# A change to a kernel

A Trainium2 kernel in raw Bass. Each change is traced through the code before it is run; then its result is given, and at the end why.

## The inputs

From the reference program:

~~~python
kernel_name = 'mk_prb_d1_jaxref_r8_938b06'
~~~

The reference program's inputs, by name, type and shape:

~~~text
L0_attn_x: float32 [16, 256, 128]
L0_attn_ln1_w: float32 [128]
L0_attn_ln1_b: float32 [128]
L0_attn_Wqk: float32 [32, 128]
L0_attn_bqk: float32 [32]
L0_attn_Wv: float32 [256, 128]
L0_attn_bv: float32 [256]
L0_attn_Wg: float32 [256, 128]
L0_attn_bg: float32 [256]
L0_attn_Wo: float32 [128, 256]
L0_attn_bo: float32 [128]
L0_attn_ln2_w: float32 [128]
L0_attn_ln2_b: float32 [128]
L0_attn_gamma: float32 [4, 32]
L0_attn_beta: float32 [4, 32]
L0_attn_pos_emb: float32 [65]
L0_ffn_W_r: float32 [128, 128]
L0_ffn_W_k: float32 [128, 128]
L0_ffn_W_v: float32 [128, 128]
L0_ffn_mu_r: float32 [128]
L0_ffn_mu_k: float32 [128]
~~~

## The kernel

This version passes the check below. Parts that the changes do not touch are left out, as marked.

~~~python
from contextlib import ExitStack
import concourse.bass as bass
from concourse import mybir
ALU = mybir.AluOpType
# ... lines 5 to 11 stand in the diff
QK = 32
E = 256
EC = E // P
GROUP = 64
HG = P // GROUP
UNIT = 512
# ... lines 18 to 30 stand in the diff
    assert x.shape[1] == SEQ and tokens % UNIT == 0 and units % 2 == 0 and units >= 4
    x_units = x.rearrange("(u b) (t p) d -> u p (b t) d", b=NB, p=P)
    out_units = out.rearrange("(u b) (t p) d -> u p (b t) d", b=NB, p=P)
    scratch = nc.dram_tensor("bias_rows", (GROUP, P), F32, kind="Internal").ap()
    with ExitStack() as ctx:
        def sb(name, shape, dt=F32):
            return ctx.enter_context(nc.sbuf_tensor(name, shape, dt))
        def sem(name):
            return ctx.enter_context(nc.semaphore(name))
        w = sb("w", [P, W_ALL])
# ... lines 41 to 55 stand in the diff
        posb = sb("posb", [2 * MAX_REL + 1, GROUP])
        biasrow = sb("biasrow", [GROUP, P])
        bias = sb("bias", [P, GROUP])
        heads = sb("heads", [P, 4 * QK])
# ... lines 60 to 66 stand in the diff
        pbias = sb("pbias", [P, EC + 1])
        X = [sb(f"X{p}", [P, NT, D]) for p in range(2)]
        st = sb("st", [P, NT, 6])
        mv = sb("mv", [P, NT, 2])
        var = sb("var", [P, 2, NT])
        rstd = sb("rstd", [P, 2, NT])
        shift1 = sb("shift1", [P, NT])
        xn = sb("xn", [P, NT, D])
        xa = sb("xa", [P, NT, D])
        xnT = sb("xnT", [P, NB, SEQ + 1])
# ... lines 77 to 82 left out
        kact = sb("kact", [P, UNIT])
        rt = sb("rt", [P, UNIT])
# ... lines 85 to 88 left out
        Z = sb("Z", [P, NB, SEQ])
# ... lines 90 to 105 left out
        ps = ctx.enter_context(nc.psum_tensor("ps", [P, 8, 512], F32))
        ident = cst[:, C_ID:C_ID + P]
        rope = cst[:, C_ROPE:C_ROPE + SEQ]
        p_lk = p_kv = p_qk = ps[:, 0, :]
        p_heads = p_k = ps[:, 1, :]
        p_r = p_o = ps[:, 2, :]
        p_att = p_v = ps[:, 3:5, :]
        p_scores = p_ffn = ps[:, 5, :]
        p_xn, p_xa = ps[:, 6, :], ps[:, 7, :]
        p_posrow = ps[0:GROUP, 3, 0:P]
        p_g = ps[:, 6:8, :]
        w_loaded, vec_loaded, cst_loaded = sem("w_loaded"), sem("vec_loaded"), sem("cst_loaded")
        brow_loaded, ln2_loaded, pos_loaded = sem("brow_loaded"), sem("ln2_loaded"), sem("pos_loaded")
# ... lines 119 to 127 stand in the diff
        xaT_done = sem("xaT_done")
        xhi_ready, xlo_ready, xnT_ready = sem("xhi_ready"), sem("xlo_ready"), sem("xnT_ready")
        step_ready, mix_ready = sem("step_ready"), sem("mix_ready")
        qk_done, s_ready, Z_ready = sem("qk_done"), sem("s_ready"), sem("Z_ready")
        heads_done, lk_done = sem("heads_done"), sem("lk_done")
        heads_ready, lk_ready = sem("heads_ready"), sem("lk_ready")
        g_done, g_ready, v_done, v_ready = sem("g_done"), sem("g_ready"), sem("v_done"), sem("v_ready")
        scores_done, a1_ready, a2_ready = sem("scores_done"), sem("a1_ready"), sem("a2_ready")
        k_done, kr_ready, kact_ready = sem("k_done"), sem("kr_ready"), sem("kact_ready")
        r_done, rt_ready = sem("r_done"), sem("rt_ready")
        ffnv_done, ffn_ready, xb_ready, rest_ready = (
            sem("ffnv_done"), sem("ffn_ready"), sem("xb_ready"), sem("rest_ready"))
        kv_done, kvh_ready, kv_ready = sem("kv_done"), sem("kvh_ready"), sem("kv_ready")
        lq_ready = sem("lq_ready")
        att_done, gated_ready, o_done = sem("att_done"), sem("gated_ready"), sem("o_done")
        stats3_ready, aggr3_ready, var3_ready, rstd3_ready, o1_ready, y_ready = (
            sem("stats3_ready"), sem("aggr3_ready"), sem("var3_ready"), sem("rstd3_ready"),
            sem("o1_ready"), sem("y_ready"))
        block = ctx.enter_context(nc.Block())
        def later(u):
            return not isinstance(u, int) or u > 0
        def pipeline(eng, first, slot, last=None):
            first()
            slot(0, 0, True)
            with eng.Fori(0, units // 2 - 1) as j:
                slot(j, 1, True)
                slot(j + 1, 0, True)
            slot(units // 2 - 1, 1, False)
            if last:
                last()
        def following(i, p):
            return (i, 1) if p == 0 else (i + 1, 0)
# ... lines 160 to 166 stand in the diff
            sp.wait_ge(biasrow_stored, 16)
            skewed = bass.AP(scratch.tensor, GROUP - 1, [[P - 1, GROUP], [1, GROUP]])
            for h in range(HG):
                sp.dma_start(bias[h * GROUP:(h + 1) * GROUP, :], skewed).then_inc(bias_loaded, 16)
            def slot(i, p, load):
                u = i * 2 + p
                if load:
                    sp.wait_ge(xa_ready, u + 1)
                    sp.wait_ge(xn_ready, u + 1)
                    sp.wait_ge(xb_ready, u + 1)
                    sp.dma_start(X[p][:], x_units[u + 2]).then_inc(x_loaded[p], 16)
                sp.wait_ge(y_ready, NT * (u + 1))
                sp.dma_start(out_units[u], Y[:]).then_inc(y_stored, 16)
            slot(0, 0, True)
            with sp.Fori(0, units // 2 - 2) as j:
                slot(j, 1, True)
                slot(j + 1, 0, True)
            slot(units // 2 - 2, 1, True)
            slot(units // 2 - 1, 0, False)
            slot(units // 2 - 1, 1, False)
            sp.wait_ge(y_stored, 16 * units)
# ... lines 188 to 194 stand in the diff
            pool.wait_ge(setup_pool, 3 + NB)
            def rstds(n):
                pool.wait_ge(var_ready, 2 * (n + 1))
                if later(n):
                    pool.wait_ge(xa_ready, n)
# ... lines 200 to 215 stand in the diff
                if later(u):
# ... lines 217 to 228 stand in the diff
                pool.wait_ge(Z_ready, u + 1)
                pool.wait_ge(heads_ready, 4 * (u + 1))
                pool.tensor_tensor(lqs[QK:2 * QK, :], hd[0:QK, :], lqs[0:QK, :].bitcast(F32),
                                   ALU.subtract).then_inc(lq_ready, 1)
                pool.wait_ge(lq_ready, u + 1)
                pool.wait_ge(ln2_loaded, 32)
                pool.wait_ge(x_loaded[p], 16 * (i + 1))
                if later(u):
                    pool.wait_ge(rest_ready, u)
                pool.tensor_tensor(xb[:], X[p][:], ln2b[:].unsqueeze(1).to_broadcast([P, NT, D]),
                                   ALU.add).then_inc(xb_ready, 1)
                if later(u):
                    rstd3s(u - 1)
                pool.wait_ge(kr_ready, u + 1)
                if later(u):
                    pool.wait_ge(ffnv_done, u)
                pool.tensor_tensor(kact[:], kr[:], kr[:], ALU.mult).then_inc(kact_ready, 1)
                pool.wait_ge(ffn_ready, u + 1)
                pool.wait_ge(xb_ready, u + 1)
                if later(u):
                    pool.wait_ge(y_ready, NT * u)
                pool.tensor_tensor(rest[:], ffn[:], xb[:].rearrange("p t d -> p (t d)"),
                                   ALU.add).then_inc(rest_ready, 1)
            def rstd3s(n):
                pool.wait_ge(var3_ready, n + 1)
                if later(n):
                    pool.wait_ge(y_ready, NT * n)
                pool.tensor_tensor(rstd3[:], var3[:], mhalf[:, 0, :], ALU.pow).then_inc(rstd3_ready, 1)
            def last():
                rstd3s(units - 1)
# ... lines 259 to 308 stand in the diff
                for t in range(NT):
                    dve.bn_stats(st[:, t, :], X[p][:, t, :]).then_inc(stats_ready, 1)
            def variances(n):
# ... lines 312 to 314 left out
                dve.tensor_scalar(var[:, 0, :], mv[:, :, 1], EPS, None, ALU.add
                                  ).then_inc(var_ready, 1)
                dve.tensor_scalar(var[:, 1, :], mv[:, :, 1], 1.0 + EPS, EPS * EPS, ALU.mult, ALU.add
                                  ).then_inc(var_ready, 1)
            def shift(n):
                dve.wait_ge(rstd_ready, n + 1)
                if later(n):
                    dve.wait_ge(xn_ready, n)
                dve.scalar_tensor_tensor(out=shift1[:], in0=mv[:, :, 0], scalar=-1.0,
# ... lines 324 to 331 stand in the diff
                                             rstd[:, 1, t:t + 1], ALU.subtract, ALU.mult)
                last.then_inc(xa_ready, 1)
            def low_part(n):
                dve.wait_ge(xhi_ready, n + 1)
                if later(n):
                    dve.wait_ge(v_done, 2 * n)
                dve.tensor_tensor(xlo[:], p_xa, xhi[:].bitcast(F32), ALU.subtract
                                  ).then_inc(xlo_ready, 1)
            def mix(dst, mu):
                dve.scalar_tensor_tensor(out=dst[:], in0=step[:], scalar=vec[:, mu:mu + 1],
                                         in1=xnT[:, :, 0:SEQ], op0=ALU.mult, op1=ALU.add
                                         ).then_inc(mix_ready, 1)
            def linear_keys(n):
                dve.wait_ge(lk_done, n + 1)
                if later(n):
                    dve.wait_ge(kv_done, n)
                dve.tensor_copy(lk[:].rearrange("p t d -> p (t d)"), p_lk[:, 0:NT * QK]
                                ).then_inc(lk_ready, 1)
            def low_kv(n):
                for b in range(NB):
                    if later(n):
                        dve.wait_ge(att_done, EC * n)
                    dve.wait_ge(kvh_ready, NB * n + b + 1)
                    dve.scalar_tensor_tensor(out=kvs[2 * QK:3 * QK, b, :],
                                             in0=p_kv[2 * b * QK:(2 * b + 1) * QK, 0:E],
                                             scalar=1.0 / SEQ, in1=kvs[0:QK, b, :].bitcast(F32),
                                             op0=ALU.mult, op1=ALU.subtract).then_inc(kv_ready, 1)
            def gate(p, n):
                for c in range(EC):
                    dve.wait_ge(g_ready, EC * n + c + 1)
                    if later(n):
                        dve.wait_ge(o_done, n)
                    dve.wait_ge(att_done, EC * n + c + 1)
                    dve.tensor_tensor(gated[:, c, :], p_att[:, c, :], g[p][:, c, :], ALU.mult
                                      ).then_inc(gated_ready, 1)
            def out_norm(n):
                dve.wait_ge(o_done, n + 1)
                for t in range(NT):
                    dve.bn_stats(st2[:, t, :], p_o[:, t * D:(t + 1) * D]).then_inc(stats3_ready, 1)
            def out_variances(n):
# ... lines 372 to 374 left out
                dve.tensor_scalar(var3[:], mv2[:, :, 1], EPS, None, ALU.add).then_inc(var3_ready, 1)
                for t in range(NT):
                    dve.scalar_tensor_tensor(out=o1[:, t, :], in0=p_o[:, t * D:(t + 1) * D],
                                             scalar=mv2[:, t, 0:1], in1=ln2w[:],
                                             op0=ALU.subtract, op1=ALU.mult).then_inc(o1_ready, 1)
            def output(n):
                dve.wait_ge(o1_ready, NT * (n + 1))
                dve.wait_ge(rest_ready, n + 1)
                if later(n):
                    dve.wait_ge(y_stored, 16 * n)
                dve.wait_ge(rstd3_ready, n + 1)
                for t in range(NT):
                    dve.scalar_tensor_tensor(out=Y[:, t, :], in0=o1[:, t, :],
                                             scalar=rstd3[:, t:t + 1], in1=rest[:, t * D:(t + 1) * D],
                                             op0=ALU.mult, op1=ALU.add).then_inc(y_ready, 1)
            def first():
# ... lines 391 to 404 stand in the diff
                    gate(1 - p, u - 1)
                if more:
                    ni, np_ = following(i, p)
                    stats(ni, np_, u + 1)
                if more:
                    dve.wait_ge(stats_ready, NT * (u + 2))
                if later(u):
                    dve.wait_ge(r_done, u)
# ... lines 413 to 427 left out
                dve.scalar_tensor_tensor(out=a1[:], scalar=1.0 / GROUP,
# ... lines 429 to 431 left out
                                         op0=ALU.mult, op1=ALU.add).then_inc(a1_ready, 1)
                linear_keys(u)
                if later(u):
                    dve.wait_ge(att_done, EC * u)
                dve.wait_ge(a1_ready, u + 1)
                for h in range(HG):
                    at = slice(h * GROUP, (h + 1) * GROUP)
                    dve.scalar_tensor_tensor(out=a2[at, :, at], in0=a1[at, :, :], scalar=0.0,
                                             in1=a1[at, :, :], op0=ALU.max, op1=ALU.mult
                                             ).then_inc(a2_ready, 1)
                if more:
                    norm_twice(np_, u + 1)
                if later(u):
                    output(u - 1)
# ... lines 446 to 451 stand in the diff
                dve.wait_ge(ffnv_done, u + 1)
                dve.scalar_tensor_tensor(out=ffn[:], in0=rt[:], scalar=1.0, in1=p_ffn,
# ... lines 454 to 460 stand in the diff
                output(n)
            pipeline(dve, first, slot, last)
        @block.scalar
        def _(act):
            act.dma_start(cst[:], consts).then_inc(cst_loaded, 16)
            act.dma_start(vec[:], vectors).then_inc(vec_loaded, 16)
            act.dma_start(pos[:], pos_emb.unsqueeze(1)).then_inc(pos_loaded, 16)
            act.dma_start(brow[:, 0:E], bv.unsqueeze(0).to_broadcast([P, E])).then_inc(brow_loaded, 16)
            act.dma_start(brow[:, E:E + D], bo.unsqueeze(0).to_broadcast([P, D])).then_inc(brow_loaded, 16)
            act.dma_start(ln2w[:], ln2_w.unsqueeze(0).to_broadcast([P, D])).then_inc(ln2_loaded, 16)
# ... lines 471 to 476 stand in the diff
                    act.wait_ge(xT_done, n)
                for t in range(NT):
# ... lines 479 to 494 stand in the diff
                if later(n):
                    act.wait_ge(Z_ready, n)
                act.activation(s[:], p_qk[0:2 * QK, :], ACT.Silu, bias=pbias[0:2 * QK, EC:EC + 1]
                               ).then_inc(s_ready, 1)
            def silu_gate(p, n):
                for c in range(EC):
                    act.wait_ge(g_done, EC * n + c + 1)
                    if c == 0 and later(n) and later(n - 1):
                        act.wait_ge(gated_ready, EC * (n - 1))
                    act.activation(g[p][:, c, :], p_g[:, c, :], ACT.Silu, bias=pbias[:, c:c + 1]
                                   ).then_inc(g_ready, 1)
            def move_heads(n):
                act.wait_ge(heads_done, n + 1)
                if later(n):
                    act.wait_ge(att_done, EC * n)
                act.activation(hd[:], p_heads, ACT.Identity).then_inc(heads_ready, 1)
                act.activation(k[QK:2 * QK, :], p_heads[2 * QK:3 * QK, :], ACT.Identity).then_inc(heads_ready, 1)
                for r in (0, 2):
                    act.activation(lqs[r * QK:(r + 1) * QK, :], p_heads[0:QK, :], ACT.Identity
                                   ).then_inc(heads_ready, 1)
            def silu_values(n):
                for h in range(2):
                    act.wait_ge(v_done, 2 * n + h + 1)
                    if later(n):
                        act.wait_ge(att_done, 2 * n)
# ... lines 520 to 530 stand in the diff
            def slot(i, p, more):
                u = i * 2 + p
                if more:
                    ni, np_ = following(i, p)
                    act.wait_ge(x_loaded[np_], 16 * (ni + 1))
                    norm(np_, u + 1)
                act.wait_ge(k_done, u + 1)
# ... lines 538 to 556 stand in the diff
                    silu_values(u + 1)
# ... lines 558 to 577 stand in the diff
                if later(n):
                    pe.wait_ge(g_ready, EC * n)
                pe.wait_ge(xa_ready, n + 1)
# ... lines 581 to 590 stand in the diff
                pe.matmul(dst, wlo[:, at:at + P], xhi[:], start=False, stop=False)
                return pe.matmul(dst, whi[:, at:at + P], xlo[:], start=False, stop=True)
            def project_qk(n):
                pe.wait_ge(xlo_ready, n + 1)
                if later(n):
# ... lines 596 to 602 stand in the diff
                if later(n):
                    pe.wait_ge(kr_ready, n)
                pe.wait_ge(Z_ready, n + 1)
                pe.matmul(p_heads, heads[:], Z[:].rearrange("p b n -> p (b n)"), start=True, stop=True
                          ).then_inc(heads_done, 1)
            def project_values(n):
                if later(n):
# ... lines 610 to 616 stand in the diff
                        dst = p_v[:, h, t * E:(t + 1) * E]
                        pe.matmul(dst, xhi[:, x], whi[:, wv], start=False, stop=False,
                                  skip_group_check=True)
                        pe.matmul(dst, xhi[:, x], wlo[:, wv], start=False, stop=False,
                                  skip_group_check=True)
                        last = pe.matmul(dst, xlo[:, x], whi[:, wv], start=False, stop=True,
                                         skip_group_check=True)
                    last.then_inc(v_done, 1)
            def linear_keys(n):
                for t in range(NT):
# ... lines 627 to 646 stand in the diff
                for t in range(NT):
                    for h in range(HG):
                        x = slice(t * P + h * GROUP, t * P + (h + 1) * GROUP)
                        last = pe.matmul(p_scores[h * GROUP:(h + 1) * GROUP,
# ... lines 651 to 667 stand in the diff
                    for b in range(NB):
                        for r in (2 * b, 2 * b + 1):
# ... lines 670 to 690 stand in the diff
                    for b in range(NB):
                        last = pe.matmul(p_att[:, c, b * SEQ:(b + 1) * SEQ],
                                         kvs[:, b, c * P:(c + 1) * P],
# ... lines 694 to 703 stand in the diff
                    for c in range(EC):
                        last = pe.matmul(p_o[:, tile(t)], gated[:, c, tile(t)],
# ... lines 706 to 714 stand in the diff
    half = QK // 2
    c = np.zeros((P, C_ALL), np.float32)
    c[:, C_ID:C_ID + P] = np.eye(P)
    inv = np.float32(10000.0) ** (-np.arange(half, dtype=np.float32) / np.float32(half))
    angle = np.arange(SEQ, dtype=np.float32)[None, :] * inv.astype(np.float32)[:, None]
    cos, sin = np.cos(angle.astype(np.float64)), np.sin(angle.astype(np.float64))
    table = np.concatenate([cos, cos, -sin, sin])
    c[:, C_ROPE:C_ROPE + SEQ] = np.concatenate([table, table])
# ... lines 723 to 729 stand in the diff
           L0_attn_beta, L0_attn_pos_emb, L0_ffn_W_r, L0_ffn_W_k, L0_ffn_W_v, L0_ffn_mu_r, L0_ffn_mu_k):
    import numpy as np
    import concourse.bacc as bacc
    from concourse.bass_utils import run_bass_kernel_spmd
    x = np.ascontiguousarray(L0_attn_x)
    half = QK // 2
    swap = np.r_[half:QK, 0:half]
    wo = np.asarray(L0_attn_Wo).T
    weights = np.concatenate(
        [L0_attn_Wqk.T, np.asarray(L0_attn_Wqk)[swap].T, L0_attn_Wv.T, L0_attn_Wg.T, wo[:P], wo[P:],
# ... lines 740 to 750 left out
    ins = {
# ... lines 752 to 763 left out
~~~

## The check

Each version is built for the chip and then run in the instruction-level simulator with its race detector on. The run must end, and the outputs must be finite and agree with the reference within bounds. A version can fail by a data race, a semaphore race, a deadlock, NaN or inf, wrong values, a read of memory that it has not written, or a refusal by the build. The simulator fills memory that was never written with NaN and refuses most reads of bytes that still belong to an earlier tile. The race detector takes semaphore waits and drains, with what follows from them, as order. Queue order serves between TensorE's matmuls and transposes, except in the row-tile case below; on another engine it does not order a compute instruction's write after an earlier compute instruction's read, whatever the distance. It also counts as data races, when nothing orders them, two engines on one PSUM bank and 32-partition quadrant, reads included; two matmuls from different row tiles of one tiling mode into one bank and quadrant; and two Pool instructions in which different Q7 cores both read or both write the same 16 partitions, the cores being counted from each operand's start partition. A wait on an engine's compute instruction covers its earlier compute instructions. Most reads of SBUF or PSUM bytes last written under another tensor's name are refused, padding included.

## Change 1, to the kernel above

~~~diff
--- before.py
+++ after.py
@@ -5,7 +5,6 @@
 ACT = mybir.ActivationFunctionType
 F32 = mybir.dt.float32
 F32R = mybir.dt.float32r
-BF16 = mybir.dt.bfloat16
 P = 128
 SEQ = 256
 D = 128
@@ -18,13 +17,14 @@
 NB = UNIT // SEQ
 NT = UNIT // P
 MAX_REL = 32
+WARM = 12
 EPS = 1e-5
 W_QK, W_V, W_G, W_O, W_R, W_K, W_F = 0, 64, 320, 576, 832, 960, 1088
 W_ALL = 1216
 V_LN1W, V_LN1B, V_MUR, V_MUK, V_BG, V_BQK, V_HEADS = 0, 1, 2, 3, 4, 6, 7
 V_ALL = 11
-C_ID, C_ROPE, C_HEADEYE, C_SEL, C_SPLIT = 0, 128, 384, 416, 544
-C_ALL = 547
+C_ID, C_ROPE, C_HEADEYE, C_SEL = 0, 128, 384, 416
+C_ALL = 544
 def block_kernel(nc, x, weights, vectors, bv, bo, ln2_w, ln2_b, pos_emb, consts, out):
     tokens = x.shape[0] * x.shape[1]
     units = tokens // UNIT
@@ -41,15 +41,9 @@
         vec = sb("vec", [P, V_ALL])
         cst = sb("cst", [P, C_ALL])
         brow = sb("brow", [P, E + D])
-        bhi = sb("bhi", [P, E + D], BF16)
-        bmid = sb("bmid", [P, E + D], BF16)
-        brest = sb("brest", [P, E + D])
-        brest2 = sb("brest2", [P, E + D])
-        bsum = sb("bsum", [P, E + D])
-        bsum2 = sb("bsum2", [P, E + D])
-        bv3 = sb("bv3", [P, 2, E], BF16)
-        bo3 = sb("bo3", [P, NT, D], BF16)
-        ones = sb("ones", [P, P], BF16)
+        brow2 = sb("brow2", [P, E + D], F32R)
+        spread = sb("spread", [P, P], F32R)
+        spread32 = sb("spread32", [P, P])
         ln2w = sb("ln2w", [P, D])
         ln2b = sb("ln2b", [P, D])
         pos = sb("pos", [2 * MAX_REL + 1, 1])
@@ -60,7 +54,6 @@
         mhalf = sb("mhalf", [P, 2, NT])
         table = sb("table", [P, 1])
         wf = sb("wf", [P, D])
-        wn = sb("wn", [P, W_O])
         whi = sb("whi", [P, W_O], F32R)
         wlo = sb("wlo", [P, W_O], F32R)
         ln1b_wide = sb("ln1b_wide", [P, P])
@@ -119,9 +112,13 @@
         biasrow_stored, bias_loaded = sem("biasrow_stored"), sem("bias_loaded")
         x_loaded = [sem(f"x_loaded{p}") for p in range(2)]
         y_stored = sem("y_stored")
-        setup_dve, setup_pe, setup_pool = sem("setup_dve"), sem("setup_pe"), sem("setup_pool")
-        split_step, posrow_ready, heads_built = sem("split_step"), sem("posrow_ready"), sem("heads_built")
+        w_rest_loaded, rope_loaded = sem("w_rest_loaded"), sem("rope_loaded")
+        setup_pool, spread_ready, heads_built = sem("setup_pool"), sem("spread_ready"), sem("heads_built")
+        posb_ready, posrow_done, posrow_ready = sem("posb_ready"), sem("posrow_done"), sem("posrow_ready")
+        ln1b_ready, wf_ready = sem("ln1b_ready"), sem("wf_ready")
         w_split, pbias_done, pbias_ready = sem("w_split"), sem("pbias_done"), sem("pbias_ready")
+        rowbias_done, brow_step = sem("rowbias_done"), sem("brow_step")
+        rstd_xa0_ready = sem("rstd_xa0_ready")
         stats_ready, aggr_ready, var_ready = sem("stats_ready"), sem("aggr_ready"), sem("var_ready")
         rstd_ready, shift1_ready = sem("rstd_ready"), sem("shift1_ready")
         xa_ready, xn_ready, xT_done = sem("xa_ready"), sem("xn_ready"), sem("xT_done")
@@ -160,7 +157,11 @@
         @block.sync
         def _(sp):
             sp.dma_start(X[0][:], x_units[0]).then_inc(x_loaded[0], 16)
-            sp.dma_start(w[:], weights).then_inc(w_loaded, 16)
+            sp.dma_start(w[:, 0:W_O], weights[:, 0:W_O]).then_inc(w_loaded, 16)
+            for b in range(NB):
+                sp.dma_start(Z[2 * QK:P, b, :], consts[2 * QK:P, C_ROPE:C_ROPE + SEQ]
+                             ).then_inc(rope_loaded, 16)
+            sp.dma_start(w[:, W_O:W_ALL], weights[:, W_O:W_ALL]).then_inc(w_rest_loaded, 16)
             sp.dma_start(X[1][:], x_units[1]).then_inc(x_loaded[1], 16)
             sp.wait_ge(posrow_ready, 1)
             sp.dma_start(scratch, biasrow[:]).then_inc(biasrow_stored, 16)
@@ -188,7 +189,7 @@
         @block.gpsimd
         def _(pool):
             pool.memset(mhalf[:], -0.5).then_inc(setup_pool, 1)
-            pool.memset(ones[:], 1.0).then_inc(setup_pool, 1)
+            pool.memset(spread32[:], 2.0 / P).then_inc(setup_pool, 1)
             for b in range(NB):
                 pool.memset(xnT[:, b, 0:1], 0.0).then_inc(setup_pool, 1)
             pool.memset(a2[:], 0.0).then_inc(setup_pool, 1)
@@ -200,16 +201,18 @@
                     pool.wait_ge(xn_ready, n)
                 pool.tensor_tensor(rstd[:], var[:], mhalf[:], ALU.pow).then_inc(rstd_ready, 1)
             def first():
-                rstds(0)
+                pool.wait_ge(var_ready, 2)
+                pool.tensor_tensor(rstd[:, 1, :], var[:, 1, :], mhalf[:, 1, :], ALU.pow
+                                   ).then_inc(rstd_xa0_ready, 1)
+                pool.tensor_tensor(rstd[:, 0, :], var[:, 0, :], mhalf[:, 0, :], ALU.pow
+                                   ).then_inc(rstd_ready, 1)
                 pool.wait_ge(cst_loaded, 16)
                 pool.wait_ge(vec_loaded, 16)
                 for h in range(4):
                     pool.tensor_scalar(heads[:, h * QK:(h + 1) * QK], cst[:, C_HEADEYE:C_HEADEYE + QK],
                                        vec[:, V_HEADS + h:V_HEADS + h + 1], None, ALU.mult
                                        ).then_inc(heads_built, 1)
-                for b in range(NB):
-                    pool.tensor_copy(Z[:, b, :], rope).then_inc(heads_built, 1)
-                pool.wait_ge(heads_built, 4 + NB)
+                pool.wait_ge(heads_built, 4)
             def slot(i, p, more):
                 u = i * 2 + p
                 pool.wait_ge(xnT_ready, u + 1)
@@ -217,12 +220,12 @@
                     pool.wait_ge(mix_ready, 2 * u)
                 pool.tensor_tensor(step[:], xnT[:, :, 1:SEQ + 1], xnT[:, :, 0:SEQ],
                                    ALU.subtract).then_inc(step_ready, 1)
-                pool.wait_ge(s_ready, u + 1)
-                if later(u):
+                if later(u):
+                    pool.wait_ge(s_ready, u + 1)
                     pool.wait_ge(heads_done, u)
-                pool.tensor_tensor(Z[0:2 * QK, :, :], s[:].rearrange("p (b n) -> p b n", b=NB),
-                                   rope[0:2 * QK, :].unsqueeze(1).to_broadcast([2 * QK, NB, SEQ]),
-                                   ALU.mult).then_inc(Z_ready, 1)
+                    pool.tensor_tensor(Z[0:2 * QK, :, :], s[:].rearrange("p (b n) -> p b n", b=NB),
+                                       rope[0:2 * QK, :].unsqueeze(1).to_broadcast([2 * QK, NB, SEQ]),
+                                       ALU.mult).then_inc(Z_ready, 1)
                 if more:
                     rstds(u + 1)
                 pool.wait_ge(rstd_ready, u + 2 if more else u + 1)
@@ -259,50 +262,34 @@
             pipeline(pool, first, slot, last)
         @block.vector
         def _(dve):
-            def put(ins, n):
-                ins.then_inc(split_step, 1)
-                dve.wait_ge(split_step, n)
             def split_weights():
-                dve.wait_ge(w_loaded, 16)
-                dve.tensor_scalar(wn[:], w[:, 0:W_O], vec[:, V_LN1W:V_LN1W + 1], None, ALU.mult
-                                  ).then_inc(w_split, 1)
                 dve.wait_ge(w_split, 1)
-                dve.tensor_copy(whi[:], wn[:]).then_inc(w_split, 1)
-                dve.wait_ge(w_split, 2)
-                dve.tensor_tensor(wlo[:], wn[:], whi[:].bitcast(F32), ALU.subtract
-                                  ).then_inc(w_split, 1)
+                dve.scalar_tensor_tensor(out=wlo[:], in0=w[:, 0:W_O], scalar=vec[:, V_LN1W:V_LN1W + 1],
+                                         in1=whi[:].bitcast(F32), op0=ALU.mult, op1=ALU.subtract
+                                         ).then_inc(w_split, 1)
             def column_biases():
-                dve.wait_ge(pbias_done, 2)
-                dve.tensor_tensor(pbias[:], vec[:, V_BG:V_BG + EC + 1], p_scores[:, E:E + EC + 1],
+                dve.wait_ge(pbias_done, 1)
+                dve.tensor_tensor(pbias[:], vec[:, V_BG:V_BG + EC + 1], p_scores[:, 0:EC + 1],
                                   ALU.add).then_inc(pbias_ready, 1)
             def row_biases():
                 dve.wait_ge(brow_loaded, 32)
-                put(dve.tensor_tensor(brow[:, 0:E], brow[:, 0:E], p_v[:, 1, 0:E], ALU.add), 1)
-                put(dve.tensor_copy(bhi[:], brow[:]), 2)
-                put(dve.tensor_tensor(brest[:], brow[:], bhi[:], ALU.subtract), 3)
-                put(dve.tensor_copy(bmid[:], brest[:]), 4)
-                put(dve.tensor_tensor(brest2[:], brest[:], bmid[:], ALU.subtract), 5)
-                split = cst[:, C_SPLIT:C_SPLIT + 3]
-                put(dve.tensor_scalar(bsum[:], bhi[:], split[:, 0:1], None, ALU.mult), 6)
-                put(dve.scalar_tensor_tensor(out=bsum2[:], in0=bmid[:], scalar=split[:, 1:2],
-                                             in1=bsum[:], op0=ALU.mult, op1=ALU.add), 7)
-                put(dve.scalar_tensor_tensor(out=bsum[:], in0=brest2[:], scalar=split[:, 2:3],
-                                             in1=bsum2[:], op0=ALU.mult, op1=ALU.add), 8)
-                dve.tensor_copy(bv3[:], bsum[:, 0:E].unsqueeze(1).to_broadcast([P, 2, E])
-                                ).then_inc(setup_dve, 1)
-                dve.tensor_copy(bo3[:], bsum[:, E:E + D].unsqueeze(1).to_broadcast([P, NT, D])
-                                ).then_inc(setup_dve, 1)
-                dve.tensor_scalar(wf[:], w[:, W_F:W_F + D], 0.5, None, ALU.mult).then_inc(setup_dve, 1)
+                dve.wait_ge(rowbias_done, 1)
+                dve.tensor_tensor(brow[:, 0:E], brow[:, 0:E], p_v[:, 1, 0:E], ALU.add
+                                  ).then_inc(brow_step, 1)
+                dve.wait_ge(brow_step, 1)
+                dve.tensor_copy(brow2[:], brow[:]).then_inc(brow_step, 1)
+                dve.wait_ge(brow_step, 2)
+                dve.tensor_tensor(brow2[P // 2:P, :], brow[P // 2:P, :],
+                                  brow2[P // 2:P, :].bitcast(F32), ALU.subtract
+                                  ).then_inc(brow_step, 1)
             def wide_columns():
-                dve.wait_ge(cst_loaded, 16)
-                dve.wait_ge(vec_loaded, 16)
-                dve.tensor_scalar(ln1b_wide[:], cst[:, C_ID:C_ID + P], 0.0,
-                                  vec[:, V_LN1B:V_LN1B + 1], ALU.mult, ALU.add).then_inc(setup_dve, 1)
                 dve.wait_ge(pos_loaded, 16)
                 dve.tensor_scalar(posb[:], cst[0:2 * MAX_REL + 1, C_ID:C_ID + GROUP], 0.0,
-                                  pos[:, 0:1], ALU.mult, ALU.add).then_inc(setup_dve, 1)
+                                  pos[:, 0:1], ALU.mult, ALU.add).then_inc(posb_ready, 1)
+                dve.tensor_scalar(ln1b_wide[:], cst[:, C_ID:C_ID + P], 0.0,
+                                  vec[:, V_LN1B:V_LN1B + 1], ALU.mult, ALU.add).then_inc(ln1b_ready, 1)
             def position_bias():
-                dve.wait_ge(setup_pe, 1)
+                dve.wait_ge(posrow_done, 1)
                 dve.tensor_copy(biasrow[:], p_posrow).then_inc(posrow_ready, 1)
             def stats(i, p, n):
                 dve.wait_ge(x_loaded[p], 16 * (i + 1))
@@ -324,8 +311,8 @@
                                          in1=rstd[:, 0, :], op0=ALU.mult, op1=ALU.mult
                                          ).then_inc(shift1_ready, 1)
             def norm_twice(p, n):
-                dve.wait_ge(rstd_ready, n + 1)
-                if later(n):
+                if later(n):
+                    dve.wait_ge(rstd_ready, n + 1)
                     dve.wait_ge(xaT_done, n)
                 for t in range(NT):
                     last = dve.tensor_scalar(xa[:, t, :], X[p][:, t, :], mv[:, t, 0:1],
@@ -391,14 +378,23 @@
                 stats(0, 0, 0)
                 dve.wait_ge(stats_ready, NT)
                 variances(0)
-                wide_columns()
+                dve.wait_ge(rstd_xa0_ready, 1)
                 norm_twice(0, 0)
                 shift(0)
+                dve.wait_ge(cst_loaded, 16)
+                dve.wait_ge(vec_loaded, 16)
+                wide_columns()
                 split_weights()
                 low_part(0)
                 column_biases()
                 position_bias()
                 row_biases()
+                dve.wait_ge(s_ready, 1)
+                dve.tensor_tensor(Z[0:2 * QK, :, :], s[:].rearrange("p (b n) -> p b n", b=NB),
+                                  rope[0:2 * QK, :].unsqueeze(1).to_broadcast([2 * QK, NB, SEQ]),
+                                  ALU.mult).then_inc(Z_ready, 1)
+                dve.wait_ge(w_rest_loaded, 16)
+                dve.tensor_scalar(wf[:], w[:, W_F:W_F + D], 0.5, None, ALU.mult).then_inc(wf_ready, 1)
             def slot(i, p, more):
                 u = i * 2 + p
                 if later(u):
@@ -446,6 +442,8 @@
                 if more:
                     low_part(u + 1)
                 low_kv(u)
+                if not more:
+                    gate(p, u)
                 dve.wait_ge(rt_ready, u + 1)
                 if later(u):
                     dve.wait_ge(rest_ready, u)
@@ -454,7 +452,6 @@
                                          op0=ALU.add, op1=ALU.mult).then_inc(ffn_ready, 1)
             def last():
                 n = units - 1
-                gate(n % 2, n)
                 out_norm(n)
                 dve.wait_ge(stats3_ready, NT * units)
                 out_variances(n)
@@ -471,6 +468,8 @@
             act.dma_start(ln2b[:], ln2_b.unsqueeze(0).to_broadcast([P, D])).then_inc(ln2_loaded, 16)
             act.wait_ge(setup_pool, 1)
             act.activation(table[:], mhalf[:, 0, 0:1], ACT.Silu)
+            act.wait_ge(setup_pool, 2)
+            act.activation(spread[:], spread32[:], ACT.Identity).then_inc(spread_ready, 1)
             def norm(p, n):
                 act.wait_ge(shift1_ready, n + 1)
                 if later(n):
@@ -479,16 +478,21 @@
                     last = act.activation(xn[:, t, :], X[p][:, t, :], ACT.Identity,
                                           bias=shift1[:, t:t + 1], scale=rstd[:, 0, t:t + 1])
                 last.then_inc(xn_ready, 1)
+            def sigmoid(n):
+                act.wait_ge(r_done, n + 1)
+                if later(n):
+                    act.wait_ge(ffn_ready, n)
+                act.activation(rt[:], p_r, ACT.Tanh, scale=0.5).then_inc(rt_ready, 1)
             def high_part(n):
                 if later(n):
                     act.wait_ge(v_done, 2 * n)
                 act.wait_ge(xaT_done, n + 1)
                 act.activation(xhi[:], p_xa, ACT.Identity).then_inc(xhi_ready, 1)
-            def transposed(n):
+            def transposed(n, src):
                 if later(n):
                     act.wait_ge(mix_ready, 2 * n)
                 act.wait_ge(xT_done, n + 1)
-                act.activation(xnT[:, :, 1:SEQ + 1], p_xn.rearrange("p (b n) -> p b n", b=NB),
+                act.activation(xnT[:, :, 1:SEQ + 1], src.rearrange("p (b n) -> p b n", b=NB),
                                ACT.Identity).then_inc(xnT_ready, 1)
             def silu_qk(n):
                 act.wait_ge(qk_done, n + 1)
@@ -520,11 +524,15 @@
                     act.activation(v[:, 2 * h:2 * h + 2, :].rearrange("p t e -> p (t e)"),
                                    p_v[:, h, :], ACT.Silu).then_inc(v_ready, 1)
             def first():
+                act.wait_ge(vec_loaded, 16)
+                act.wait_ge(w_loaded, 16)
+                act.activation(whi[:], w[:, 0:W_O], ACT.Identity, scale=vec[:, V_LN1W:V_LN1W + 1]
+                               ).then_inc(w_split, 1)
+                high_part(0)
                 norm(0, 0)
-                high_part(0)
-                transposed(0)
                 act.wait_ge(pbias_ready, 1)
                 silu_qk(0)
+                transposed(0, p_o)
                 silu_gate(0, 0)
                 move_heads(0)
                 silu_values(0)
@@ -538,19 +546,19 @@
                 if later(u):
                     act.wait_ge(kact_ready, u)
                 act.activation(kr[:], p_k, ACT.Relu).then_inc(kr_ready, 1)
-                act.wait_ge(r_done, u + 1)
-                if later(u):
-                    act.wait_ge(ffn_ready, u)
-                act.activation(rt[:], p_r, ACT.Tanh, scale=0.5).then_inc(rt_ready, 1)
+                if more:
+                    sigmoid(u)
                 act.wait_ge(kv_done, u + 1)
                 if later(u):
                     act.wait_ge(att_done, EC * u)
                 for b in range(NB):
                     act.activation(kvs[0:2 * QK, b, :], p_kv[2 * b * QK:2 * (b + 1) * QK, 0:E],
                                    ACT.Identity, scale=1.0 / SEQ).then_inc(kvh_ready, 1)
+                if not more:
+                    sigmoid(u)
                 if more:
                     high_part(u + 1)
-                    transposed(u + 1)
+                    transposed(u + 1, p_xn)
                     silu_qk(u + 1)
                     silu_gate(1 - p, u + 1)
                     move_heads(u + 1)
@@ -558,20 +566,27 @@
             pipeline(act, first, slot)
         @block.tensor
         def _(pe):
-            pe.wait_ge(cst_loaded, 16)
-            pe.wait_ge(setup_dve, 2)
-            pe.matmul(p_posrow, posb[:], cst[0:2 * MAX_REL + 1, C_SEL:C_SEL + P],
-                      start=True, stop=True).then_inc(setup_pe, 1)
-            def ln1_biases():
+            def warm_up():
+                pe.wait_ge(spread_ready, 1)
+                for _ in range(WARM):
+                    pe.matmul(p_k, spread[:], spread[:].unsqueeze(1).to_broadcast([P, NT, P]),
+                              start=True, stop=True)
+            def column_products():
+                pe.wait_ge(posb_ready, 1)
+                pe.matmul(p_posrow, posb[:], cst[0:2 * MAX_REL + 1, C_SEL:C_SEL + P],
+                          start=True, stop=True).then_inc(posrow_done, 1)
+                pe.wait_ge(vec_loaded, 16)
                 pe.wait_ge(w_loaded, 16)
                 b = vec[:, V_LN1B:V_LN1B + 1]
+                for c in range(EC):
+                    pe.matmul(p_scores[:, c:c + 1], w[:, W_G + c * P:W_G + (c + 1) * P], b,
+                              start=True, stop=True)
+                pe.matmul(p_scores[:, EC:EC + 1], w[:, W_QK:W_QK + P], b,
+                          start=True, stop=True).then_inc(pbias_done, 1)
+            def row_product():
+                pe.wait_ge(ln1b_ready, 1)
                 pe.matmul(p_v[:, 1, 0:E], ln1b_wide[:], w[:, W_V:W_V + E], start=True, stop=True
-                          ).then_inc(pbias_done, 1)
-                for c in range(EC):
-                    pe.matmul(p_scores[:, E + c:E + c + 1], w[:, W_G + c * P:W_G + (c + 1) * P], b,
-                              start=True, stop=True)
-                pe.matmul(p_scores[:, E + EC:E + EC + 1], w[:, W_QK:W_QK + P], b,
-                          start=True, stop=True).then_inc(pbias_done, 1)
+                          ).then_inc(rowbias_done, 1)
             def tile(t):
                 return slice(t * P, (t + 1) * P)
             def transposes_xa(n):
@@ -581,10 +596,10 @@
                 for t in range(NT):
                     last = pe.transpose(p_xa[:, tile(t)], xa[:, t, :], ident)
                 last.then_inc(xaT_done, 1)
-            def transposes_xn(n):
+            def transposes_xn(n, dst):
                 pe.wait_ge(xn_ready, n + 1)
                 for t in range(NT):
-                    last = pe.transpose(p_xn[:, tile(t)], xn[:, t, :], ident)
+                    last = pe.transpose(dst[:, tile(t)], xn[:, t, :], ident)
                 last.then_inc(xT_done, 1)
             def project(dst, at):
                 pe.matmul(dst, whi[:, at:at + P], xhi[:], start=True, stop=False)
@@ -596,7 +611,8 @@
                     pe.wait_ge(kv_ready, NB * n)
                 project(p_qk, W_QK).then_inc(qk_done, 1)
             def project_gate(n):
-                pe.wait_ge(xnT_ready, n + 1)
+                if later(n):
+                    pe.wait_ge(xnT_ready, n + 1)
                 for c in range(EC):
                     project(p_g[:, c, :], W_G + c * P).then_inc(g_done, 1)
             def rotary_heads(n):
@@ -610,7 +626,8 @@
                     pe.wait_ge(gated_ready, EC * n)
                 wv = slice(W_V, W_V + E)
                 for h in range(2):
-                    pe.matmul(p_v[:, h, :], ones[:], bv3[:].rearrange("p a e -> p (a e)"),
+                    pe.matmul(p_v[:, h, :], spread[:],
+                              brow2[:, 0:E].unsqueeze(1).to_broadcast([P, 2, E]),
                               start=True, stop=False, skip_group_check=True)
                     for t in range(2):
                         x = tile(2 * h + t)
@@ -627,20 +644,7 @@
                     last = pe.transpose(p_lk[:, t * QK:(t + 1) * QK], hd[3 * QK:P, tile(t)],
                                         cst[3 * QK:P, C_ID + 3 * QK:C_ID + P])
                 last.then_inc(lk_done, 1)
-            def first():
-                transposes_xa(0)
-                ln1_biases()
-                transposes_xn(0)
-                pe.wait_ge(w_split, 3)
-                project_qk(0)
-                project_gate(0)
-                pe.wait_ge(heads_built, 4 + NB)
-                rotary_heads(0)
-                pe.wait_ge(setup_pool, 3 + NB)
-                pe.wait_ge(setup_dve, 5)
-                project_values(0)
-            def slot(i, p, more):
-                u = i * 2 + p
+            def scores(u):
                 if later(u):
                     pe.wait_ge(ffn_ready, u)
                 pe.wait_ge(heads_ready, 4 * u + 2)
@@ -651,17 +655,20 @@
                                                   t * GROUP:(t + 1) * GROUP],
                                          k[QK:2 * QK, x], hd[QK:2 * QK, x], start=True, stop=True)
                 last.then_inc(scores_done, 1)
-                linear_keys(u)
+            def mix_keys(u):
+                pe.wait_ge(w_rest_loaded, 16)
                 pe.wait_ge(heads_ready, 4 * (u + 1))
                 pe.wait_ge(mix_ready, 2 * (u + 1))
                 pe.matmul(p_k, w[:, W_K:W_K + D], xk[:].rearrange("p b n -> p (b n)"),
                           start=True, stop=True).then_inc(k_done, 1)
+            def receptance(u):
                 if later(u):
                     pe.wait_ge(o1_ready, NT * u)
                 for t in range(NT):
                     last = pe.matmul(p_r[:, tile(t)], xr[:].rearrange("p b n -> p (b n)")[:, tile(t)],
                                      w[:, W_R:W_R + D], start=True, stop=True)
                 last.then_inc(r_done, 1)
+            def keys_by_values(u):
                 pe.wait_ge(v_ready, 2 * (u + 1))
                 pe.wait_ge(lk_ready, u + 1)
                 for t in range(2):
@@ -670,21 +677,13 @@
                             last = pe.matmul(p_kv[r * QK:(r + 1) * QK, 0:E], lk[:, 2 * b + t, :],
                                              v[:, 2 * b + t, :], start=(t == 0), stop=(t == 1))
                 last.then_inc(kv_done, 1)
-                if more:
-                    transposes_xa(u + 1)
+            def quadratic(u):
                 pe.wait_ge(a2_ready, HG * (u + 1))
                 for c in range(EC):
                     for t in range(NT):
                         pe.matmul(p_att[:, c, tile(t)], v[:, t, c * P:(c + 1) * P], a2[:, t, :],
                                   start=(t == 0), stop=False, skip_group_check=True)
-                pe.wait_ge(kact_ready, u + 1)
-                for t in range(NT):
-                    last = pe.matmul(p_ffn[:, tile(t)], kact[:, tile(t)], wf[:],
-                                     start=True, stop=True)
-                last.then_inc(ffnv_done, 1)
-                if more:
-                    transposes_xn(u + 1)
-                    project_qk(u + 1)
+            def linear(u):
                 pe.wait_ge(lq_ready, u + 1)
                 pe.wait_ge(kv_ready, NB * (u + 1))
                 for c in range(EC):
@@ -694,10 +693,16 @@
                                          lqs[:, b * SEQ:(b + 1) * SEQ],
                                          start=False, stop=True, skip_group_check=True)
                     last.then_inc(att_done, 1)
-                if more:
-                    project_gate(u + 1)
+            def mix_values(u):
+                pe.wait_ge(wf_ready, 1)
+                pe.wait_ge(kact_ready, u + 1)
+                for t in range(NT):
+                    last = pe.matmul(p_ffn[:, tile(t)], kact[:, tile(t)], wf[:],
+                                     start=True, stop=True)
+                last.then_inc(ffnv_done, 1)
+            def project_output(u):
                 pe.wait_ge(rt_ready, u + 1)
-                pe.matmul(p_o, ones[:], bo3[:].rearrange("p t d -> p (t d)"),
+                pe.matmul(p_o, spread[:], brow2[:, E:E + D].unsqueeze(1).to_broadcast([P, NT, D]),
                           start=True, stop=False, skip_group_check=True)
                 pe.wait_ge(gated_ready, EC * (u + 1))
                 for t in range(NT):
@@ -706,9 +711,46 @@
                                          w[:, W_O + c * D:W_O + (c + 1) * D], start=False,
                                          stop=(c == EC - 1), skip_group_check=True)
                 last.then_inc(o_done, 1)
-                if more:
+            def first():
+                warm_up()
+                pe.wait_ge(cst_loaded, 16)
+                transposes_xa(0)
+                column_products()
+                pe.wait_ge(w_split, 2)
+                project_qk(0)
+                row_product()
+                project_gate(0)
+                transposes_xn(0, p_o)
+                pe.wait_ge(heads_built, 4)
+                pe.wait_ge(rope_loaded, 16 * NB)
+                rotary_heads(0)
+                pe.wait_ge(brow_step, 3)
+                project_values(0)
+            def slot(i, p, more):
+                u = i * 2 + p
+                scores(u)
+                linear_keys(u)
+                mix_keys(u)
+                if more:
+                    receptance(u)
+                    keys_by_values(u)
+                    transposes_xa(u + 1)
+                    quadratic(u)
+                    mix_values(u)
+                    transposes_xn(u + 1, p_xn)
+                    project_qk(u + 1)
+                    linear(u)
+                    project_gate(u + 1)
+                    project_output(u)
                     rotary_heads(u + 1)
                     project_values(u + 1)
+                else:
+                    keys_by_values(u)
+                    quadratic(u)
+                    linear(u)
+                    receptance(u)
+                    mix_values(u)
+                    project_output(u)
             pipeline(pe, first, slot)
 def constants():
     import numpy as np
@@ -723,7 +765,6 @@
     c[:, C_HEADEYE:C_HEADEYE + QK] = np.tile(np.eye(QK), (4, 1))
     away = np.minimum(np.abs(np.arange(P) - (GROUP - 1)), MAX_REL)
     c[:, C_SEL:C_SEL + P] = np.arange(P)[:, None] == away[None, :]
-    c[0:3, C_SPLIT:C_SPLIT + 3] = np.eye(3)
     return c
 def kernel(L0_attn_x, L0_attn_ln1_w, L0_attn_ln1_b, L0_attn_Wqk, L0_attn_bqk, L0_attn_Wv, L0_attn_bv,
            L0_attn_Wg, L0_attn_bg, L0_attn_Wo, L0_attn_bo, L0_attn_ln2_w, L0_attn_ln2_b, L0_attn_gamma,
~~~

### Trace

1. Hunks in order.
   - BF16 dropped; WARM = 12; C_SPLIT removed, C_ALL 544.
   - Bias buffers (bhi through ones) become brow2 and spread (F32R) and spread32; wn goes.
   - New semaphores, among them w_rest_loaded, rope_loaded, brow_step and rstd_xa0_ready.
   - SP: w in two loads; Z[64:128] loaded by DMA.
   - Pool: spread32 memset; unit 0 rstd in two parts; the Z copies and unit 0's Z product go.
   - DVE: new split_weights, column_biases, row_biases and wide_columns; unit 0's Z product; wf later; last gate moved into the slot.
   - ACT: spread, whi; high_part(0) before norm; transposed(n, src); sigmoid moved in the last slot.
   - PE: warm-up on bank 1, column sums at bank 5 columns 0..2, row_product on bank 4, unit 0 xn transposes into p_o (bank 2), slot cut into functions with another order for the last unit.

2. Setup counts. Pool memsets are mhalf, spread32, two xnT columns and a2: 5 = 3+NB. ACT waits `setup_pool, 2` before reading spread32, the second memset. PE's removed wait on setup_pool had also covered a2. DVE waits rstd_xa0_ready, issued by Pool after its own wait for 5, so DVE's a2 writes follow the memset, and PE reads a2 after a2_ready.

3. Does DVE read rstd too early in unit 0? norm_twice(0, 0) reads rstd[:, 1], covered by `dve.wait_ge(rstd_xa0_ready, 1)`. shift(0) reads rstd[:, 0] after rstd_ready 1. The first rstd_ready increment comes from first(), the second from rstds(1), and Pool then waits `u + 2` = 2. The mv reads are covered because Pool waited for var_ready 2 first.

4. Weights. ACT waits for vec_loaded and w_loaded, writes whi and raises w_split to 1. DVE waits 1, computes w*vec - whi and raises it to 2; PE waits 2. The two increments are ordered. whi uses columns 0..575, exactly the first load. W_O and later columns are read by PE after `pe.wait_ge(w_rest_loaded, 16)` in mix_keys; wf is written after DVE's own wait and read after wf_ready.

5. Does the new start deadlock?
   - DVE: xa, shift, posb, ln1b, then w_split 1 and xhi_ready.
   - ACT: whi, then xaT_done, which needs xa, cst and, through the warm-up before it, spread_ready, which ACT raised before whi.
   - PE: warm-up, transposes_xa, posb_ready, bias products, w_split 2 and xlo_ready. DVE's low_part supplies the last before it waits on pbias_done.
   - PE then does project_qk, row_product, gate, and waits xn_ready. ACT's norm(0, 0) follows high_part(0) and needs only shift1_ready.
   - PE's rotary_heads waits Z_ready from DVE; DVE needs rowbias_done (already passed on PE) and s_ready, for which ACT needs qk_done and pbias_ready. No cycle. DVE's wait for w_rest_loaded is met by a DMA that SP issued before its posrow_ready wait.

6. PSUM in first().
   - Bank 1 warm-up is read by nobody; p_heads overwrites it from PE with start=True.
   - Bank 3 posrow is read by DVE before the brow steps, and bank 4's row product by the first brow step; project_values(0) waits `brow_step, 3`, covering both.
   - Bank 5 is read by column_biases before brow_step, so scores(0) is later.
   - Bank 7: ACT reads p_xa, DVE reads it after xhi_ready, PE's gate product comes after xlo_ready. Bank 6 holds nothing in unit 0, so dropping the xnT_ready wait there leaves no reader exposed.
   - Bank 2: ACT reads p_o in transposed(0, p_o). The next writer is receptance(0), after mix_ready 2, which follows step_ready and xnT_ready. Closed.

7. Z. The DMA writes partitions 64..127, two transfers, and PE waits 32. The rows equal the old copies, since the DMA reads `consts[2 * QK:P, C_ROPE:C_ROPE + SEQ]`, the same rows of consts that the old copies took through rope. DVE writes 0..63 with both SBUF inputs starting at partition 0, after s_ready 1 and cst_loaded. Pool waits Z_ready 1 in slot 0, so its own increment for u=1 follows DVE's; it also waits heads_done 1 before overwriting. A semaphore race on Z_ready is closed by Pool's `pool.wait_ge(Z_ready, u + 1)`. ACT's s rewrite for unit 1 waits Z_ready 1.

8. Removing Pool's Z product in slot 0: is the lqs instruction exposed to earlier Pool work on other cores? `pool.wait_ge(rstd_ready, u + 2 ...)` still stands before it and covers earlier Pool instructions.

9. Bias values. spread is 2/128 = 1/64. Rows 0..63 of brow2 hold the rounded value, rows 64..127 the difference: 64·hi/64 + 64·lo/64 = hi + lo. All partitions of brow are equal, because ln1b_wide repeats one column. The in-place subtraction reads and writes the same elements, both SBUF inputs start at partition 64, and waits at 1 and 2 separate the steps. project_output reads columns E..E+D, covered by PE's brow_step wait.

10. New operands. `spread[:].unsqueeze(1).to_broadcast([P, NT, P])` and the brow2 views give 512 moving columns, one bank, with a zero step in the free dimension. The output view is flat [P, 512] while the moving view is 3-D with the same count. The Trainium skill gives pattern steps per dimension and no rule against this; whether the builder compares ranks is not printed, so a small doubt stays. The matmul is fp32r on both sides, and both were written as F32R by ACT or DVE.

11. PE slot, middle trip (u=3): the order scores, lk, k, r, kv, xa, quadratic, ffn, xn, qk, linear, gate, output, heads, values equals the old one. g_ready guards banks 6 and 7 before the next transposes.

12. Last unit. PE order: scores, lk, k, kv, quadratic, linear, r, ffn, output. ACT: kr, kvs, then sigmoid, matching kv before r. DVE: output(u-1) (o1 of u-1 complete), low_kv, gate(p, u), then rt_ready. The gate needs att_done, from linear, which needs lq_ready and kv_ready only; neither needs rt or ffn. receptance waits o1_ready 4u, already met. Pool supplies kact without ffn_ready of this unit. No cycle.

13. Last-unit banks. Gate c=0 reads bank 3 while PE writes bank 4; c=1 waits for the second att_done. receptance writes bank 2 after o1_ready; mix_values writes bank 5 after a2_ready, so after DVE's a1 read. project_output rewrites bank 2 after `pe.wait_ge(rt_ready, u + 1)`, which covers ACT's read. `gate(p, u)` has p=1 and u=units-1, equal to the old n % 2 and n. kvs stays guarded by att_done EC*u.

14. Weighing. No order, count or value fault was found. The riskiest new access is unit 0's use of bank 2 for xn: it closes through `pe.wait_ge(mix_ready, 2 * (u + 1))` ahead of receptance. The remaining doubt is a build refusal of the broadcast moving operand. The forecast is a pass.

Verdict before the run: it passes the check (chance of passing: 88 in 100).

### Result

The version passed the check.

## Why change 1 passed

A near version deadlocked:

~~~text
DeadlockException: Deadlock detected!
simulate(): machine quiescent with 30 timeline(s) still parked — deadlock:
  Core 0: DVE waits for ACT, ACT waits for PE, PE waits for DVE.
  The program has branches, so an instruction said to be still to come may never run.
  Core 0: DVE is stuck at I-680 (TensorScalarPtr, kernel.py:342): kvh_ready (Sem165) is 14 and must be >= 15. ACT I-937 (Activation, kernel.py:552) would add 1, but comes 3 inst
~~~

From that version to this one:

~~~diff
--- before.py
+++ after.py
@@ -479,4 +479,9 @@
                                           bias=shift1[:, t:t + 1], scale=rstd[:, 0, t:t + 1])
                 last.then_inc(xn_ready, 1)
+            def sigmoid(n):
+                act.wait_ge(r_done, n + 1)
+                if later(n):
+                    act.wait_ge(ffn_ready, n)
+                act.activation(rt[:], p_r, ACT.Tanh, scale=0.5).then_inc(rt_ready, 1)
             def high_part(n):
                 if later(n):
@@ -542,8 +547,6 @@
                     act.wait_ge(kact_ready, u)
                 act.activation(kr[:], p_k, ACT.Relu).then_inc(kr_ready, 1)
-                act.wait_ge(r_done, u + 1)
-                if later(u):
-                    act.wait_ge(ffn_ready, u)
-                act.activation(rt[:], p_r, ACT.Tanh, scale=0.5).then_inc(rt_ready, 1)
+                if more:
+                    sigmoid(u)
                 act.wait_ge(kv_done, u + 1)
                 if later(u):
@@ -552,4 +555,6 @@
                     act.activation(kvs[0:2 * QK, b, :], p_kv[2 * b * QK:2 * (b + 1) * QK, 0:E],
                                    ACT.Identity, scale=1.0 / SEQ).then_inc(kvh_ready, 1)
+                if not more:
+                    sigmoid(u)
                 if more:
                     high_part(u + 1)
~~~

The riskiest place is the last unit. There PE runs `keys_by_values(u)`, `quadratic(u)` and `linear(u)` before `receptance(u)`. `linear` waits `kv_ready` at `NB * (u + 1)`, DVE's `low_kv` raises that only after `kvh_ready`, and ACT raises `kvh_ready` with its kvs copies. So ACT must not wait for `r_done` before those copies. The line that ensures this is `if not more: sigmoid(u)`, placed after the kvs loop.

The near version had `act.wait_ge(r_done, u + 1)` before `act.wait_ge(kv_done, u + 1)` in every slot. Its message shows DVE at `kvh_ready` 14, needing 15. With NB = 2, 15 = 2·7 + 1, so this is u = 7, b = 0. That fits the last of eight units, where ACT likely waited for `r_done` 8 and PE for `kv_ready` 16; the message gives the cycle DVE, ACT, PE but not those two semaphores. Where `more` is true, `receptance(u)` precedes `keys_by_values(u)` on PE, so `sigmoid(u)` before the copies matches it.

The deciding rule comes from the code: each engine's program reaches its waits in order, so ACT must not wait for an increment of PE's ahead of an increment of its own that PE needs first, directly or through DVE.

The trace in hindsight. Step 12 decided it: it set ACT's "kr, kvs, then sigmoid" against PE's order and found no cycle, the exact place where the near version hung. Step 14 instead ranked unit 0's bank 2 as riskiest. Step 6's path through `mix_ready` rests partly on left-out DVE lines; a printed path also closes it, since ACT's `transposed(0, p_o)` precedes `move_heads(0)` and PE waits `heads_ready` 4 before `receptance(0)`. The pass settles step 10's doubt about the broadcast moving operand for the build and simulator; no chip run is shown.

To carry over. When the last trip of a pipeline gets its own instruction order on one engine, walk that trip on each engine that feeds it or waits on it, and check that no wait stands ahead of an increment which the reordered engine needs first.
